# A change to a kernel

A Trainium2 kernel in Tile. Each change is traced through the code before it is run; then its result is given, and at the end why.

## The inputs

From the reference program:

~~~python
kernel_name = 'mk_adaln_ffn_d4_seqx_r8_c55d27'
~~~

The reference program's inputs, by name, type and shape:

~~~text
x: float32 [64, 32, 512]
itok_B_3_7: int32 [64]
itok_B_2_6: int32 [64]
itok_Bx16_0_63: int32 [64, 16]
itok_B_207_1644: int32 [64]
itok_B_0_30: int32 [64]
L0_cond_weight: float32 [8, 512, 512]
L0_ffn_gate_w: float32 [512, 8]
L0_ffn_up_w: float32 [512, 1024]
L0_ffn_down_w: float32 [1024, 512]
L0_ffn_fc1_w: float32 [512, 256]
L0_ffn_fc2_w: float32 [256, 512]
L0_ffn_expert_w: float32 [256, 256]
L0_ffn_ln_gamma: float32 [512]
L0_ffn_ln_beta: float32 [512]
L1_cond_W_gate: float32 [1376, 512]
L1_cond_W_up: float32 [1376, 512]
L1_cond_W_down: float32 [512, 1376]
L1_cond_A_gate: float32 [1, 16, 16, 512]
L1_cond_B_gate: float32 [1, 16, 1376, 16]
L1_cond_A_up: float32 [1, 16, 16, 512]
L1_cond_B_up: float32 [1, 16, 1376, 16]
L1_cond_A_down: float32 [1, 16, 16, 1376]
L1_cond_B_down: float32 [1, 16, 512, 16]
L1_ffn_W_base: float32 [512, 512]
L1_ffn_b_base: float32 [512]
L1_ffn_W_gate: float32 [8, 512]
L1_ffn_W_thr: float32 [1, 512]
L1_ffn_b_thr: float32 [1]
L1_ffn_A: float32 [8, 16, 512]
L1_ffn_B: float32 [8, 512, 16]
L2_cond_Wq: float32 [4096, 512]
L2_cond_Wk: float32 [1024, 512]
L2_cond_Wv: float32 [1024, 512]
L2_cond_Wo: float32 [512, 4096]
L2_cond_q_norm_w: float32 [128]
L2_cond_k_norm_w: float32 [128]
L2_cond_k_cache: float32 [64, 32, 8, 128]
L2_cond_v_cache: float32 [64, 32, 8, 128]
L2_ffn_W_base: float32 [512, 512]
L2_ffn_b_base: float32 [512]
L2_ffn_W_router: float32 [8, 512]
L2_ffn_A: float32 [8, 16, 512]
L2_ffn_B: float32 [8, 512, 16]
L3_cond_weights: float32 [32, 32, 32]
L3_ffn_W: float32 [512, 512]
L3_ffn_bias: float32 [512]
L3_ffn_A: float32 [16, 16, 512]
L3_ffn_Bf: float32 [16, 512, 16]
L3_ffn_coeffs: float32 [16]
L3_ffn_scales: float32 [16]
~~~

## The kernel

This version passes the check below. Parts that the changes do not touch are left out, as marked.

~~~python
from contextlib import ExitStack, nullcontext
from functools import partial
import numpy as np
import concourse.bacc as bacc
import concourse.bass as bass
import concourse.tile as tile
from concourse import mybir
from concourse.bass import ds
from concourse.bass_utils import run_bass_kernel_spmd
from concourse.masks import make_identity
F32 = mybir.dt.float32
I32 = mybir.dt.int32
# ... lines 13 to 16 left out
PSUM = bass.MemoryType.PSUM
DRAM = bass.MemoryType.DRAM
P = 128
B, S, D = 64, 32, 512
NT = B * S // P
SEQ = P // S
KC = D // P
F1 = 1376
FC = [(o, min(P, F1 - o)) for o in range(0, F1, P)]
HQ, HK, HD = 32, 8, 128
# ... lines 27 to 29 left out
HKP = HK // HALVES
HQP = HQ // HALVES
# ... lines 32 to 36 left out
TWO_PI_HI = 6.28125
TWO_PI_LO = float(2 * np.pi - TWO_PI_HI)
ROUND = 12582912.0
PI_BELOW = 3.1415925
class Common:
# ... lines 42 to 48 stand in the diff
        self.minus_half = pool.tile([P, 2 * HK], F32, name="minus_half")
        self.nc.gpsimd.memset(self.minus_half, -0.5)
    def on_pe(self, ins):
        if self.last_pe is not None:
            self.tc.add_manual_dep(
                ins.ins, self.last_pe,
# ... lines 55 to 67 stand in the diff
        return t
    def numbers(self, src, n, **kw):
        nc = self.nc
        with self.tc.issue_after(self.last_load) if self.last_load else nullcontext():
            _, values = nc.values_load_multi_w_load_instructions(
                src, engines=[mybir.EngineType.SP], min_val=0, max_val=n - 1, **kw)
        return values
    def load_by(self, dst, src):
        with self.tc.issue_after(self.last_load) if self.last_load else nullcontext():
            self.last_load = self.nc.sync.dma_start(dst, src).ins
    def row(self, pool, name):
        src = self.a[name]
        n = src.shape[-1]
        return self.load(pool, name + "_row", [P, n], src.to_broadcast([P, n]))
    def chunks(self, pool, name, k=None):
        src = self.a[name]
        return self.load(pool, name, [P, src.shape[0] // P, src.shape[1]],
                         src.rearrange("(k p) n -> p k n", p=P))
    def transposed(self, psum, tag, src, dst, n=KC):
        nc = self.nc
        pt = psum.tile([P, n, P], F32, tag=tag, name="transposed")
        for c in range(n):
            nc.tensor.transpose(pt[:, c, :], src[:, c * P:(c + 1) * P], self.ident)
        nc.scalar.copy(dst, pt)
    def accumulate(self, out, pairs):
        for i, (lhsT, rhs) in enumerate(pairs):
            self.nc.tensor.matmul(out, lhsT, rhs, start=i == 0, stop=i == len(pairs) - 1)
# ... lines 95 to 107 stand in the diff
    INT, LAT, NE = 1024, 256, 8
    G = 4
    N = G * P
# ... lines 111 to 124 stand in the diff
                              a["xT"][:, g * N:(g + 1) * N].rearrange("(k p) n -> p k n", p=P))
            nc.sync.dma_start(xT[:, k, :], a["xT"][k * P:(k + 1) * P, g * N:(g + 1) * N])
        def pieces(pool, name):
            src = a[name]
            t = pool.tile([P, src.shape[0] // P, src.shape[1]], F32, name=name)
# ... lines 130 to 138 left out
        numbers = fp.tile([1, B], I32, name="numbers")
        nc.vector.tensor_copy(numbers, bounded)
        xTs = [tx.tile([P, KC, N], F32, name="xT") for _ in range(2)]
        sets = fp.tile([P, KC, n_sets, D], F32, name="sets")
        for k in range(KC):
            for g, xT in enumerate(xTs):
                transposed_x(g, k, xT)
# ... lines 146 to 153 stand in the diff
        fc2 = c.chunks(wp, "fc2_0")
        gamma, beta = c.row(wp, "gamma0"), c.row(wp, "beta0")
        def sets_of(g, *engines):
            _, ids = nc.values_load_multi_w_load_instructions(
                numbers[0:1, SEQ * G * g:SEQ * G * (g + 1)], engines=engines,
# ... lines 159 to 176 stand in the diff
        def part(out, pairs, first, last):
# ... lines 178 to 228 stand in the diff
                r = tp.tile([P, 1], F32, name="routed_by")
                nc.vector.tensor_tensor(r, top[:, 0:1], top[:, 1:2], ALU.add)
                self.routed = tp.tile([P, LAT], F32, name="routed")
# ... lines 232 to 238 stand in the diff
                pt = ps.tile([P, n, P], F32, tag="tr", name="transposed")
                for m in range(n):
                    c.on_pe(nc.tensor.transpose(pt[:, m, :], self.routed[:, m * P:(m + 1) * P], c.ident))
                self.eT = tp.tile([P, n, P], F32, name="eT")
                nc.scalar.copy(self.eT, pt)
            def last(self):
                part(self.pd, [(self.eT[:, m, :], fc2[:, m, :]) for m in range(LAT // P)], False, True)
                stats = tp.tile([P, nc.vector.BN_STATS_DIM], F32, name="stats")
                nc.vector.bn_stats(stats, self.pd)
                mv = tp.tile([P, nc.vector.BN_AGGR_DIM], F32, name="mv")
                nc.vector.bn_aggr(mv, stats)
                rstd = tp.tile([P, 1], F32, name="rstd")
                nc.vector.tensor_scalar(rstd, mv[:, 1:2], 1e-5, None, ALU.add)
                c.inverse_root(rstd, 1)
                z = tp.tile([P, D], F32, name="z")
                nc.vector.tensor_scalar(z, self.pd, mv[:, 0:1], rstd, ALU.subtract, ALU.mult)
                nc.gpsimd.tensor_tensor(z, z, gamma, ALU.mult)
# ... lines 256 to 274 stand in the diff
            for t in range(G):
# ... lines 276 to 289 stand in the diff
    w = []
    def rows():
        w.append(pool.tile([P, 4, D // 2], F32, name="blocks", bufs=2))
        for n, block in enumerate(blocks):
            c.load_by(w[0][:, n, :], block)
    def add():
        t = pool.tile([P, 4, D // 2], F32, name="sums")
        (b11, b12, b21, b22), (t1, t2, t3, t4) = ([v[:, n, :] for n in range(4)] for v in (w[0], t))
        nc.gpsimd.tensor_tensor(t1, b12, b11, ALU.subtract)
        nc.gpsimd.tensor_tensor(t3, b22, b12, ALU.subtract)
        nc.gpsimd.tensor_tensor(t2, b22, t1, ALU.subtract)
        nc.gpsimd.tensor_tensor(t4, b21, t2, ALU.subtract)
        c.last_sum = nc.gpsimd.dma_start(dst, t).ins
    return rows, add
def column_blocks(a, h, g):
    if g == 0:
        return [a[n][:, h * D:(h + 1) * D] for n in ("WkT", "WvT")]
    at = (h * HKP + 2 * (g - 1)) * D
    return [a["WqT"][:, at + n * D:at + (n + 1) * D] for n in range(2)]
def all_sums(c, pool, sums):
    a, H = c.a, D // 2
    for h in range(HALVES):
        for g in range(GB):
            left, right = column_blocks(a, h, g)
            for k in range(KC // 2):
                for n in range(2):
                    q = slice(n * H, (n + 1) * H)
                    yield sum_up(c, pool, [w[(k + KC // 2 * i) * P:(k + KC // 2 * i + 1) * P, q]
                                           for i in range(2) for w in (left, right)],
                                 sums["in", h][:, g, :, k, q])
        for k in range(HQP // 2):
# ... lines 321 to 327 stand in the diff
    NE, R = 8, 16
    NFC = len(FC)
    NS = SEQ * G
    n_cat = NE * R + NE + 1
    n_sets = a["A1x"].shape[0]
    K2 = KC // 2
    AHEAD = 7
    with ExitStack() as ctx:
        rp = ctx.enter_context(tc.tile_pool(name="l1_first_halves", bufs=1))
        aps = [ctx.enter_context(tc.tile_pool(name=f"l1_gathered{i}", bufs=1)) for i in range(2)]
        xp = ctx.enter_context(tc.tile_pool(name="l1_x", bufs=4))
        gup = ctx.enter_context(tc.tile_pool(name="l1_gate_up", bufs=1))
        wp = ctx.enter_context(tc.tile_pool(name="l1_weights", bufs=1))
        wdp = ctx.enter_context(tc.tile_pool(name="l1_down", bufs=AHEAD))
        gp = ctx.enter_context(tc.tile_pool(name="l1_group", bufs=1))
        tp = ctx.enter_context(tc.tile_pool(name="l1_tile", bufs=2))
        sum_p = ctx.enter_context(tc.tile_pool(name="l1_sums", bufs=1))
        ps = ctx.enter_context(tc.tile_pool(name="l1_psum", bufs=1, space=PSUM))
        ids = c.load(kp, "ids1", [P, NT // G], a["ids1"], I32)
# ... lines 347 to 350 left out
        rows = kp.tile([P, NT // G], I32, name="rows")
# ... lines 352 to 362 left out
        def product(out, lhsT, rhs, start, stop, more=False):
            c.on_pe(nc.tensor.matmul(out, lhsT, rhs, start=start, stop=stop, skip_group_check=more))
        class Group:
            def __init__(self, g):
                self.g = g
                self.h, self.po = [None] * G, [None] * G
                self.a, self.b, self.c, self.part, self.first, self.wd = {}, {}, {}, {}, {}, []
            def load_x(self):
                self.xs = [xp.tile([P, D], F32, name="xt") for _ in range(G)]
# ... lines 372 to 388 left out
                    self.xT = gp.tile([P, KC, N], F32, name="xT")
# ... lines 390 to 433 left out
            def block(self, f, m, out, start=False):
                o, w = FC[f]
                for k in range(K2):
                    product(out[:w, :P], blocks[m][:, k, o:o + w], self.lhs[m][:, k, :],
                            start and k == 0, k == K2 - 1, more=not start)
# ... lines 439 to 445 left out
            def kept(self, f, name, src):
                w = FC[f][1]
                t = tp.tile([P, P], F32, name=name)
                nc.scalar.copy(t[:w], src[:w, :P])
                self.part[f][name] = t
# ... lines 451 to 474 left out
                self.up = tp.tile([P, 2, P], F32, name="up", bufs=1)
# ... lines 476 to 513 left out
                    self.pz = [ps.tile([P, 2, N], F32, tag=tag, bufs=2, name="pz") for tag in "ab"]
# ... lines 515 to 564 left out
            def turn(self, t):
                pt = ps.tile([P, P], F32, tag="lo", name="hwT_ps")
                c.on_pe(nc.tensor.transpose(pt, self.h[t].rearrange("p e r -> p (e r)"), c.ident))
                self.h[t] = tp.tile([P, P], F32, name="hwT")
                nc.scalar.copy(self.h[t], pt)
            def out(self, t):
                product(self.po[t], self.h[t], wB, False, True)
# ... lines 572 to 583 stand in the diff
        nc.vector.tensor_scalar(nb_thr, nb_thr, -1.0, None, ALU.mult)
        b11, b21, b12, b22 = [w[:, k * K2:(k + 1) * K2, :] for w in (wg, wu) for k in range(2)]
        t = gup.tile([P, 3, K2, F1], F32, name="sums_gate_up")
        blocks = {1: b11, 2: b21, 3: b22, 4: b12, 5: t[:, 0], 6: t[:, 1], 7: t[:, 2]}
        def sums_of(f):
# ... lines 589 to 591 left out
            v11, v21, v12, v22, t1, t2, t3 = (v[:, :, o:o + w] for v in
# ... lines 593 to 691 left out
    for name, turn in (("cos", 0.25), ("sin", 0.0)):
# ... lines 693 to 708 left out
        with tc.tile_pool(name="l2_setup", bufs=1) as scratch:
# ... lines 710 to 739 left out
def attention(c, known, x_in, y_part, y_out, sums, tail):
# ... lines 741 to 743 left out
    with ExitStack() as outer:
        xp = outer.enter_context(tc.tile_pool(name="l2_x", bufs=1))
        wk = outer.enter_context(tc.tile_pool(name="l2_work", bufs=1))
        kp = outer.enter_context(tc.tile_pool(name="l2_fixed", bufs=1))
        op = outer.enter_context(tc.tile_pool(name="l2_weights", bufs=1))
        ctx = outer.enter_context(ExitStack())
        cp = ctx.enter_context(tc.tile_pool(name="l2_cache", bufs=2, side="right"))
        qp = ctx.enter_context(tc.tile_pool(name="l2_tile", bufs=2, side="right"))
        ps = ctx.enter_context(tc.tile_pool(name="l2_psum", bufs=1, space=PSUM))
        cos, sin, rows, lens = known.cos, known.sin, known.rows, known.lens
# ... lines 754 to 763 left out
        def part(out, pairs, first, last):
            for i, (lhsT, rhs) in enumerate(pairs):
                c.on_pe(nc.tensor.matmul(out, lhsT, rhs, start=first and i == 0,
                                         stop=last and i == len(pairs) - 1))
# ... lines 768 to 823 left out
        K2 = KC // 2
        def wp_tile(name="wp", tag="wp", **kw):
# ... lines 826 to 838 left out
            def __init__(self, n):
                self.h = steps[2 * n][0]
                self.T = [steps[2 * n + i][1] for i in range(2)]
                self.c, self.qT, self.kT, self.v, self.tabs = {}, {}, {}, {}, {}
            def load(self):
                self.xt = [c.load(xp, "xt", [P, D], x_in(T), bufs=2) for T in self.T]
# ... lines 845 to 855 left out
                    self.xT = xp.tile([P, 2, KC, P], F32, name="xT")
# ... lines 857 to 876 left out
                acc = ps.tile([P, D], F32, tag="mm", bufs=2, name="pq" if g else "pkv")
# ... lines 878 to 909 left out
        H = D // 2
        KH = HQP // 2
        QH = KH // 2
# ... lines 913 to 927 left out
            def __init__(self, n):
                self.h, self.n = steps[2 * n][0], n
                self.T = [steps[2 * n + i][1] for i in range(2)]
# ... lines 931 to 953 left out
                    self.acc = ps.tile([P, D], F32, tag="mm", bufs=2, name="py")[:, :H]
# ... lines 955 to 1004 left out
        def turned(i):
            pr = prs[i % 3]
            pt = transposes("pt", "prT_ps", [pr[:, n * P:(n + 1) * P] for n in range(n_c)])
            prT = wk.tile([P, n_c, P], F32, name="prT")
            last_prT.append(nc.scalar.copy(prT, pt).ins)
            return prT
# ... lines 1011 to 1085 left out
        for _ in range(8):
# ... lines 1087 to 1093 left out
        held = []
# ... lines 1095 to 1143 left out
        for s, (h, T) in enumerate(steps):
# ... lines 1145 to 1151 left out
            if s % 2 == 0:
# ... lines 1153 to 1159 left out
                if not last_pair:
# ... lines 1161 to 1176 left out
                    for g in range(GB):
                        for m, i in zip(p.ORDER, ats[g]):
                            at(i, partial(p.product, g, m), partial(later.append, next_wp))
                            if g and m != 1 and m != 5 and m != 6:
                                at(i, partial(put_off, s * 2 * per + i + 1 + WAIT[m], waiting))
# ... lines 1182 to 1244 left out
class Tail:
    NE, R = 8, 16
    def __init__(self, c):
        self.c = c
    def between(self, x_in, y_in, x_out):
        self.x_in, self.y_in, self.x_out = x_in, y_in, x_out
        return self
    def numbers(self, pool):
        c, nc, a = self.c, self.c.nc, self.c.a
        self.by = c.load(pool, "coeffs3", [P, 2], a["coeffs3"])
# ... lines 1255 to 1257 left out
        ids = c.load(pool, "ids3", [P, NT], a["ids3"], I32)
# ... lines 1259 to 1262 left out
        self.rows = pool.tile([P, NT], I32, name="rows3")
        nc.vector.tensor_copy(self.rows, rows_f)
        self.own = c.load(pool, "own3", [P, SEQ], a["own3"])
    def weights(self, x_pool, work_pool, pool, pair):
# ... lines 1267 to 1279 left out
        def last():
            self.w3_pairs = square("W3T")
            self.w3 = [t[:, k, :] for t in self.w3_pairs for k in range(2)]
        def low_rank():
# ... lines 1284 to 1286 left out
            for k in range(0, KC, 2):
                t = work_pool.tile([P, REP, HD], F32, name="cat2", tag="swapped", bufs=2)
                t = t.rearrange("p h d -> p (h d)")[:, :2 * n].rearrange("p (k n) -> p k n", n=n)
                c.load_by(t, src[:, k:k + 2, :])
                self.cat += [t[:, 0, :], t[:, 1, :]]
            self.wB = work_pool.tile([P, REP, HD], F32, name="B2", tag="squares").rearrange("p h d -> p (h d)")
            c.load_by(self.wB, a["B2"])
# ... lines 1294 to 1302 stand in the diff
            self.c.nc.vector.tensor_scalar(self.B3[:, n, :], self.B3[:, n, :], self.by[:, n:n + 1],
                                           None, ALU.mult)
    def fold(self, psum, m):
        c, nc = self.c, self.c.nc
        pw = psum.tile([P, D], F32, tag="mm", bufs=2, name="pw")
        for n in range(2):
            c.on_pe(nc.tensor.matmul(pw, self.A3[:, n, m * P:(m + 1) * P], self.B3[:, n, :],
                                     start=n == 0, stop=n == 1))
        nc.vector.tensor_tensor(self.w3[m], pw, self.w3[m], ALU.add)
    def run(self):
        c, tc, nc, a = self.c, self.c.tc, self.c.nc, self.c.a
        NE, R, K2, H = self.NE, self.R, KC // 2, D // 2
        PAIRS = NT // 2
        HALF = (slice(0, H), slice(H, D))
        with ExitStack() as ctx:
            ip = ctx.enter_context(tc.tile_pool(name="l3_in", bufs=2, side="right"))
            xp = ctx.enter_context(tc.tile_pool(name="l3_x", bufs=5, side="right"))
            fp = ctx.enter_context(tc.tile_pool(name="l3_sums", bufs=1, side="right"))
# ... lines 1321 to 1327 stand in the diff
                                             stop=last and i == len(pairs) - 1, skip_group_check=more))
            def copy_sums(ws, name):
                lo, hi = ws
                b11, b12, b21, b22 = lo[:, :, :H], lo[:, :, H:], hi[:, :, :H], hi[:, :, H:]
                t = fp.tile([P, 3, K2, H], F32, name=name)
                t1, t2, t3 = (t[:, n] for n in range(3))
                dve.tensor_tensor(t1, b12, b11, ALU.subtract)
                dve.tensor_tensor(t3, b22, b12, ALU.subtract)
# ... lines 1336 to 1339 left out
            class Plain:
                def __init__(self, tags, xT, w, updated):
                    self.po = [ps.tile([P, D], F32, tag=tags[t], name="po") for t in range(2)]
                    self.xT, self.w, self.updated = xT, w, updated
                def sums(self):
                    return iter(())
                def step(self, t, u):
                    part(self.po[t], [(self.xT[:, t, k, :], self.w[k // K2][:, k % K2, :]) for k in (2 * u, 2 * u + 1)],
                         u == 0, u == 1 and not self.updated)
                def update(self, t, lhsT, rhs):
                    part(self.po[t], [(lhsT, rhs)], False, True)
                def result(self, t, out, x):
                    dve.tensor_tensor(out, self.po[t], x, ALU.add)
            class Blocks:
                def __init__(self, tags, xT, w, outs, xs, updated):
                    self.tags, self.xT, self.w, self.outs, self.xs, self.updated = tags, xT, w, outs, xs, updated
                def sums(self):
                    x11, x12, x21, x22 = [self.xT[:, t, k * K2:(k + 1) * K2, :] for t in range(2) for k in range(2)]
                    s = tp.tile([P, 4, K2, P], F32, name="block_sums")
                    s1, s2, s3, s4 = [s[:, i] for i in range(4)]
                    self.lhs = {1: x11, 2: x12, 3: s4, 4: x22, 5: s1, 6: s2, 7: s3}
                    return iter([partial(dve.tensor_tensor, *v) for v in
                                 ((s1, x21, x22, ALU.add), (s2, s1, x11, ALU.subtract),
# ... lines 1363 to 1369 stand in the diff
                def p(self, m):
                    bank = {1: 0, 6: 0, 7: 0, 4: 0, 2: 1, 5: 2, 3: 2}[m]
                    first = m in (1, 2, 5)
                    if m == 1:
                        self.acc = [ps.tile([P, D], F32, tag=tag, name="acc") for tag in self.tags]
                    out = self.acc[bank][:, :H]
                    part(out, [(self.lhs[m][:, k, :], self.w[m][:, k, :]) for k in range(K2)], first, True, not first)
# ... lines 1377 to 1384 left out
                def update(self, t, lhsT, rhs):
                    for u in range(2):
                        bank, at = {(0, 0): (1, 0), (0, 1): (2, 0), (1, 0): (0, 0), (1, 1): (1, 1)}[t, u]
                        part(self.acc[bank][:, HALF[at]], [(lhsT, rhs[:, HALF[u]])], False, True, True)
                def result(self, t, out, x):
# ... lines 1390 to 1393 left out
                    else:
                        dve.tensor_tensor(out[:, HALF[0]], a_[:, :H], x[:, HALF[0]], ALU.add)
                        if self.updated:
                            dve.tensor_tensor(self.v5, b_[:, H:], self.v5, ALU.add)
                        dve.tensor_tensor(out[:, HALF[1]], out[:, HALF[1]], self.v5, ALU.add)
            def load(T):
                t = tiles[T]
                t["y"] = c.load(ip, "y", [P, D], self.y_in(T), bufs=3)
                t["x"] = c.load(xp, "x", [P, D], self.x_in(T))
                sel = t["sel"] = xp.tile([P, S], F32, name="sel")
# ... lines 1404 to 1410 stand in the diff
                pt = ps.tile([P, KC, P], F32, tag=tag, name="yT_ps")
                for k in range(KC):
# ... lines 1413 to 1436 stand in the diff
                                  ALU.is_equal, ALU.mult)
                dve.tensor_tensor(e[:, 0, :], e[:, 0, :], e[:, 1, :], ALU.add)
# ... lines 1439 to 1455 stand in the diff
            def low_rank(T):
# ... lines 1457 to 1462 stand in the diff
                t["mix"] = mix.rearrange("p j d -> p (j d)")
            def mixed(T, tag="tr"):
                t = tiles[T]
                pz = ps.tile([P, KC, P], F32, tag=tag, name="pz")
                for k in range(KC):
# ... lines 1468 to 1486 stand in the diff
                load(T)
            turn(0)
            turn(1, "h")
            base_w = copy_sums(self.base, "base_sums")
            for T in range(2, 4):
                load(T)
            order = (1, 5, 2, 6, 3, 7, 4)
# ... lines 1494 to 1501 stand in the diff
                    for _ in range(count):
# ... lines 1503 to 1511 stand in the diff
                next_of(base, 2)
                if n:
                    mixed(2 * old + 1)
                    if n == 1:
                        w3_w = copy_sums(self.w3_pairs, "w3_sums")
                    w = lasts[old] = last_of(old)
                    sums = w.sums()
                    next_of(sums)
                    last = iter([partial(w.p, m) for m in (1, 2, 5, 6, 3, 7, 4)])
                else:
# ... lines 1522 to 1527 stand in the diff
                    turn(2 * n + 2)
                next_of(last, 2)
# ... lines 1530 to 1559 stand in the diff
        dram = ctx.enter_context(tc.tile_pool(name="scratch", bufs=1, space=DRAM))
        def scratch(name):
            tiles = [dram.tile([P, D], F32, name=f"{name}_{t}") for t in range(NT)]
            return lambda t: tiles[t]
        def rows(name):
            return lambda t: a[name][t * P:(t + 1) * P, :]
        x = rows("x")
        for n in layers:
# ... lines 1568 to 1570 left out
            if n != 0 and n == next(m for m in layers if m):
                kp = ctx.enter_context(tc.tile_pool(name="known", bufs=1))
                last = Tail(c)
                last.numbers(kp)
                known = Known(c, kp)
                sums = {}
                for h in range(HALVES):
# ... lines 1578 to 1587 stand in the diff
    p = np.arange(P)
    f32 = np.float32
    def low_rank(b):
        return T(b, (0, 2, 1)).reshape(-1, b.shape[1])
    def per_row(ids, n):
        return T(np.repeat(ids, n).reshape(-1, P))
    i = {k: np.asarray(v) for k, v in i.items()}
# ... lines 1595 to 1598 left out
    first = [i[f"L1_cond_A_{n}"][0] for n in ("gate", "up", "down")]
    first = np.concatenate(first + [np.zeros((*first[0].shape[:2], -F1 % P), f32)], axis=2)
    first = T(first.reshape(*first.shape[:2], -1, P), (0, 3, 1, 2))
# ... lines 1602 to 1653 left out
~~~

## The check

Each version is built for the chip and then run in the instruction-level simulator with its race detector on. The run must end, and the outputs must be finite and agree with the reference within bounds. A version can fail by a data race, a semaphore race, a deadlock, NaN or inf, wrong values, a read of memory that it has not written, or a refusal by the build. The simulator fills memory that was never written with NaN and refuses most reads of bytes that still belong to an earlier tile. Tile gives a tile its slot at its first write; tiles of one tag take their slots in the order in which the code first writes them, while other ready work may be reordered; a deadlock over slots is found when the kernel is built. The race detector takes semaphore waits and drains, with what follows from them, as order. Queue order serves between TensorE's matmuls and transposes, except in the row-tile case below; on another engine it does not order a compute instruction's write after an earlier compute instruction's read, whatever the distance. It also counts as data races, when nothing orders them, two engines on one PSUM bank and 32-partition quadrant, reads included; two matmuls from different row tiles of one tiling mode into one bank and quadrant; and two Pool instructions in which different Q7 cores both read or both write the same 16 partitions, the cores being counted from each operand's start partition. A wait on an engine's compute instruction covers its earlier compute instructions. Most reads of SBUF or PSUM bytes last written under another tensor's name are refused, padding included.

## Change 1, to the kernel above

~~~diff
--- before.py
+++ after.py
@@ -42,7 +42,7 @@
     def __init__(self, ctx, tc, a):
         self.tc, self.nc, self.a = tc, tc.nc, a
         self.last_load = self.last_sum = None
-        self.last_pe = self.last_dve = None
+        self.last_pe = None
         pool = ctx.enter_context(tc.tile_pool(name="common", bufs=1))
         self.ident = pool.tile([P, P], F32, name="ident")
         make_identity(self.nc, self.ident)
@@ -55,13 +55,6 @@
                 mybir.DependencyInfo(mybir.DependencyClass.NoSync, mybir.DependencyReason.DATA),
                 reason="order on TensorE")
         self.last_pe = ins.ins.name
-    def on_dve(self, ins):
-        if self.last_dve is not None:
-            self.tc.add_manual_dep(
-                ins.ins, self.last_dve,
-                mybir.DependencyInfo(mybir.DependencyClass.NoSync, mybir.DependencyReason.DATA),
-                reason="order on VectorE")
-        self.last_dve = ins.ins.name
     def load(self, pool, name, shape, src, dtype=F32, **kw):
         t = pool.tile(shape, dtype, name=name, **kw)
         self.nc.sync.dma_start(t, src)
@@ -95,13 +88,17 @@
     def inverse_root(self, t, n):
         self.nc.gpsimd.tensor_tensor(t, t, self.minus_half[:, :n], ALU.pow)
 class Ordered:
-    def __init__(self, c):
-        self.c = c
+    def __init__(self, c, engine):
+        self.tc, self.engine, self.last = c.tc, engine, None
     def __getattr__(self, name):
         def call(*args, **kw):
-            ins = getattr(self.c.nc.vector, name)(*args, **kw)
-            self.c.on_dve(ins)
-            return ins
+            ins = getattr(self.engine, name)(*args, **kw).ins
+            if self.last is not None:
+                self.tc.add_manual_dep(
+                    ins, self.last,
+                    mybir.DependencyInfo(mybir.DependencyClass.NoSync, mybir.DependencyReason.DATA),
+                    reason="order on an engine")
+            self.last = ins.name
         return call
 def layer0(c, x_in, x_out):
     tc, nc, a = c.tc, c.nc, c.a
@@ -111,14 +108,14 @@
     n_sets = a["cond0T"].shape[0]
     with ExitStack() as ctx:
         fp = ctx.enter_context(tc.tile_pool(name="l0_first", bufs=1))
-        sp = ctx.enter_context(tc.tile_pool(name="l0_seq_weights", bufs=3))
+        sp = ctx.enter_context(tc.tile_pool(name="l0_seq_weights", bufs=2))
         tx = ctx.enter_context(tc.tile_pool(name="l0_transposed_x", bufs=2))
         up_p = ctx.enter_context(tc.tile_pool(name="l0_up", bufs=1))
         wp = ctx.enter_context(tc.tile_pool(name="l0_weights", bufs=1))
         xp = ctx.enter_context(tc.tile_pool(name="l0_x", bufs=2))
         gp = ctx.enter_context(tc.tile_pool(name="l0_group", bufs=2))
         tp = ctx.enter_context(tc.tile_pool(name="l0_tile", bufs=2))
-        ps = ctx.enter_context(tc.tile_pool(name="l0_psum", bufs=2, space=PSUM))
+        ps = ctx.enter_context(tc.tile_pool(name="l0_psum", bufs=1, space=PSUM))
         def transposed_x(g, k, xT=None):
             if k is None:
                 return c.load(tx, "xT", [P, KC, N],
@@ -146,8 +143,8 @@
             for e in range(n_sets):
                 nc.sync.dma_start(sets[:, k, e, :], a["cond0T"][e, k * P:(k + 1) * P, :])
         up = pieces(up_p, "up0")
-        fc1T = c.chunks(fp, "fc1T_0")
-        expert = c.chunks(fp, "expert0")
+        fc1T = [c.load(tp, "fc1T", [P, D], a["fc1T_0"][k * P:(k + 1) * P, :], tag="z") for k in range(LAT // P)]
+        expert = c.load(xp, "expert", [P, LAT // P, LAT], a["expert0"].rearrange("(k p) n -> p k n", p=P), tag="xt")
         latent = wp.tile([P, KC, LAT + NE], F32, name="latent")
         nc.sync.dma_start(latent[:, :, LAT:], a["gate0"].rearrange("(k p) n -> p k n", p=P))
         down = pieces(wp, "down0")
@@ -159,18 +156,20 @@
                 min_val=0, max_val=n_sets - 1,
                 skip_runtime_bounds_check_because="numbers holds them between the bounds")
             return ids
-        def step(py, xT, ids, t, k, by):
-            w = sp.tile([P, SEQ, D], F32, name="w")
+        def rows(ids, t, k, by, dve=nc.vector, act=nc.scalar, early=False):
+            w = gp.tile([P, SEQ, D], F32, name="w", tag="yT") if early else sp.tile([P, SEQ, D], F32, name="w")
             for j in range(SEQ):
-                (nc.vector.tensor_copy if j < by else nc.scalar.copy)(
+                (dve.tensor_copy if j < by else act.copy)(
                     w[:, j, :], sets[:, k, ds(ids[SEQ * t + j], 1), :].rearrange("p a o -> p (a o)"))
+            return w
+        def tile_product(py, xT, w, t, k):
             for j in range(SEQ):
                 q = slice(S * j, S * j + S)
                 c.on_pe(nc.tensor.matmul(
                     py[q, :], xT[:, k, t * P + S * j:t * P + S * j + S], w[:, j, :],
                     start=k == 0, stop=k == KC - 1))
-        def turned(yT, t, y):
-            pt = ps.tile([P, KC, P], F32, tag="tr", name="transposed")
+        def turned(yT, t, y, tag="tr"):
+            pt = ps.tile([P, KC, P], F32, tag=tag, name="transposed")
             for k in range(KC):
                 c.on_pe(nc.tensor.transpose(pt[:, k, :], y[:, k * P:(k + 1) * P], c.ident))
             nc.scalar.copy(yT[:, :, t * P:(t + 1) * P], pt)
@@ -178,51 +177,128 @@
             for i, (lhsT, rhs) in enumerate(pairs):
                 c.on_pe(nc.tensor.matmul(out, lhsT, rhs, start=first and i == 0,
                                          stop=last and i == len(pairs) - 1))
+        def block(out, w, x, first):
+            for k in range(K2):
+                c.on_pe(nc.tensor.matmul(out, w[:, k, :], x[:, k, :], start=first and k == 0, stop=k == K2 - 1,
+                                         skip_group_check=not first))
         def accumulators():
-            return [ps.tile([P, D], F32, tag=f"y{t}", bufs=1, name="py") for t in range(G)]
-        def products(g, xT):
-            ids, pys = sets_of(g, mybir.EngineType.DVE), accumulators()
-            for k in range(KC):
-                for t in range(G):
-                    step(pys[t], xT, ids, t, k, SEQ)
-                    yield pys
+            return [ps.tile([P, D], F32, tag=f"y{t}", name="py") for t in range(G)]
+        class First:
+            def __init__(self, g):
+                self.ids, self.xT, self.pys, self.filled = sets_of(g, *BOTH), None, None, []
+                self.todo = iter([(k, t) for k in range(KC) for t in range(G)])
+            def fill(self, dve, act):
+                for _ in range(2):
+                    at = next(self.todo, None)
+                    if at:
+                        self.filled.append((rows(self.ids, at[1], at[0], SEQ - 1, dve, act), *at))
+            def form(self):
+                if self.pys is None:
+                    self.pys = accumulators()
+                for w, k, t in self.filled:
+                    tile_product(self.pys[t], self.xT, w, t, k)
+                self.filled = []
         def copied(py, t):
             y = tp.tile([P, D], F32, name="y")
             (nc.scalar.copy if t % 2 else nc.vector.tensor_copy)(y, py)
             return y
-        ids = [sets_of(g, mybir.EngineType.DVE, mybir.EngineType.Activation) for g in range(2)]
-        pys = accumulators() + [ps.tile([P, D], F32, tag=("tr", "mm")[t // 2], name="py") for t in range(G)]
+        BOTH = mybir.EngineType.DVE, mybir.EngineType.Activation
+        K2, H, FH = KC // 2, N // 2, INT // P // 2
+        hTs = {}
+        b11, b12, b21, b22 = [up[:, k * K2:(k + 1) * K2, n * D:(n + 1) * D] for k in range(2) for n in range(2)]
+        t_up = up_p.tile([P, 3, K2, D], F32, name="up_sums")
+        blocks = {1: b11, 2: b21, 3: b22, 4: b12, 5: t_up[:, 0], 6: t_up[:, 1], 7: t_up[:, 2]}
+        def up_sums(f, dve=nc.vector):
+            v11, v12, v21, v22, t1, t2, t3 = (v[:, :, f * P:(f + 1) * P] for v in
+                                              (b11, b12, b21, b22, t_up[:, 0], t_up[:, 1], t_up[:, 2]))
+            dve.tensor_tensor(t1, v12, v11, ALU.subtract)
+            dve.tensor_tensor(t3, v22, v12, ALU.subtract)
+            dve.tensor_tensor(t2, v22, t1, ALU.subtract)
+            dve.tensor_tensor(v12, v21, t2, ALU.subtract)
+        class Up:
+            def __init__(self, g):
+                self.g, self.done, self.held = g, 0, None
+                self.dve, self.act = nc.vector, nc.scalar
+            def sums(self):
+                x11, x12, x21, x22 = [yTs[self.g][:, k * K2:(k + 1) * K2, t * H:(t + 1) * H]
+                                      for t in range(2) for k in range(2)]
+                s = tx.tile([P, 4, K2, H], F32, name="y_sums", tag="xT")
+                s1, s2, s3, s4 = [s[:, i] for i in range(4)]
+                nc.vector.tensor_tensor(s1, x21, x22, ALU.add)
+                nc.vector.tensor_tensor(s2, s1, x11, ALU.subtract)
+                nc.vector.tensor_tensor(s3, x11, x21, ALU.subtract)
+                nc.vector.tensor_tensor(s4, x12, s2, ALU.subtract)
+                self.x = {1: x11, 2: x12, 3: s4, 4: x22, 5: s1, 6: s2, 7: s3}
+            def kept(self, name, src):
+                t = tp.tile([P, H], F32, name=name, bufs=1)
+                self.act.copy(t, src)
+                return t
+            def squared(self, v):
+                self.act.activation(v, v, AF.Relu)
+                self.act.activation(v, v, AF.Square)
+            def p(self, f, m):
+                if self.done == 0:
+                    hTs[self.g] = gp.tile([P, INT // P, N], F32, name="hT", tag="hT", bufs=1)
+                self.done += 1
+                h = [hTs[self.g][:, f + FH * n, :] for n in range(2)]
+                w = blocks[m][:, :, f * P:(f + 1) * P]
+                if m == 1:
+                    self.a = ps.tile([P, D], F32, tag="a", name="acc_a")[:, :H]
+                elif m == 2:
+                    self.b = ps.tile([P, D], F32, tag="b", name="acc_b")
+                elif m == 5:
+                    self.c = ps.tile([P, D], F32, tag="c", name="acc_c")[:, :H]
+                out = {2: self.b[:, :H], 4: self.b[:, H:]}[m] if m in (2, 4) else self.c if m in (3, 5) else self.a
+                block(out, w, self.x[m], m in (1, 2, 5))
+                if m == 1:
+                    self.v1 = self.kept("v1", out)
+                    if self.held is not None:
+                        self.squared(self.held)
+                elif m == 5:
+                    self.v5 = self.kept("v5", out)
+                elif m == 6:
+                    self.v6 = self.kept("v6", out)
+                elif m == 2:
+                    self.dve.tensor_tensor(h[0][:, :H], out, self.v1, ALU.add)
+                elif m == 3:
+                    self.dve.tensor_tensor(h[1][:, :H], out, self.v6, ALU.add)
+                elif m == 7:
+                    self.v7 = self.kept("v7", out)
+                    self.dve.tensor_tensor(h[1][:, H:], out, self.v5, ALU.add)
+                    self.squared(h[1])
+                elif m == 4:
+                    self.dve.tensor_tensor(h[0][:, H:], out, self.v7, ALU.add)
+                    self.held = h[0]
+                    if f == FH - 1:
+                        self.squared(h[0])
+        ids = [sets_of(g, *BOTH) for g in range(2)]
+        pys = accumulators() + [ps.tile([P, D], F32, tag=("tr", "a", "b", "c")[t], name="py") for t in range(G)]
         for k in range(KC):
             for t in range(2 * G):
-                step(pys[t], xTs[t // G], ids[t // G], t % G, k, 3 - t % 2)
+                w = rows(ids[t // G], t % G, k, 3 - t % 2, early=t % 4 > 1)
+                tile_product(pys[t], xTs[t // G], w, t % G, k)
         yTs = [gp.tile([P, KC, N], F32, name="yT") for _ in range(2)]
         second = gp.tile([P, INT // P, N], F32, name="second", tag="hT", bufs=1)
         for n in range(G):
             (nc.vector.tensor_copy if n % 2 else nc.scalar.copy)(second[:, n, :], pys[G + n])
         for t in range(G):
-            turned(yTs[0], t, copied(pys[t], t))
+            turned(yTs[0], t, copied(pys[t], t), ("tr", "c")[t % 2])
+        ups = [Up(0)]
+        ups[0].sums()
+        up_sums(0)
         for t in range(G):
-            turned(yTs[1], t, second[:, t, :])
+            turned(yTs[1], t, second[:, t, :], ("tr", "c")[t % 2])
         def latent_rows(m):
             pl = ps.tile([P, LAT], F32, tag="tr", name="pfe")
-            part(pl, [(fc1T[:, k, m * P:(m + 1) * P], expert[:, k, :]) for k in range(LAT // P)], True, True)
+            part(pl, [(fc1T[k][:, m * P:(m + 1) * P], expert[:, k, :]) for k in range(LAT // P)], True, True)
             nc.scalar.copy(latent[:, m, :LAT], pl)
-        hTs = {}
-        def features(g, f):
-            if f == 0:
-                hTs[g] = gp.tile([P, INT // P, N], F32, name="hT", tag="hT", bufs=1)
-            ph = ps.tile([P, N], F32, tag="mm", name="ph")
-            part(ph, [(up[:, k, f * P:(f + 1) * P], yTs[g][:, k, :]) for k in range(KC)], True, True)
-            h = hTs[g][:, f, :]
-            nc.scalar.activation(h, ph, AF.Relu)
-            nc.vector.tensor_tensor(h, h, ph, ALU.mult)
         class Tile:
             def __init__(self, T):
                 self.T, self.g = T, T // G
                 self.q = slice(T % G * P, (T % G + 1) * P)
             def choose(self):
                 self.xt = c.load(xp, "xt", [P, D], x_in(self.T))
-                pl = ps.tile([P, LAT + NE], F32, tag="tr", name="pl")
+                pl = ps.tile([P, LAT + NE], F32, tag="a", name="pl")
                 part(pl, [(yTs[self.g][:, k, self.q], latent[:, k, :]) for k in range(KC)], True, True)
                 top = tp.tile([P, 8], F32, name="top")
                 nc.vector.max(top, pl[:, LAT:])
@@ -232,7 +308,7 @@
                 nc.scalar.activation(self.routed, pl[:, :LAT], AF.Copy, scale=r)
             def shared(self, fs):
                 if 0 in fs:
-                    self.pd = ps.tile([P, D], F32, tag="mm", name="pd")
+                    self.pd = ps.tile([P, D], F32, tag=("b", "c", "b", "y2")[self.T % G], name="pd")
                 part(self.pd, [(hTs[self.g][:, f, self.q], down[:, f, :]) for f in fs], 0 in fs, False)
             def turn(self):
                 n = LAT // P
@@ -256,19 +332,28 @@
                 nc.gpsimd.tensor_tensor(self.xt, self.xt, beta, ALU.add)
                 nc.vector.tensor_tensor(z, z, self.xt, ALU.add)
                 nc.sync.dma_start(x_out(self.T), z)
-        for m in range(KC):
-            features(0, m)
-            latent_rows(m)
+        order = (1, 5, 6, 2, 7, 3, 4)
+        ups[0].dve, ups[0].act = Ordered(c, nc.vector), Ordered(c, nc.scalar)
+        for f in range(FH):
+            if f + 1 < FH:
+                up_sums(f + 1, ups[0].dve)
+            for m in order:
+                ups[0].p(f, m)
+            latent_rows(f)
         groups = NT // G
         tiles = [Tile(T) for T in range(NT)]
-        done = {0: KC}
+        more = None
         for g in range(groups):
             xT = transposed_x(g + 1, None) if 0 < g < groups - 1 else None
-            more = iter(()) if xT is None else products(g + 1, xT)
-            for f in range(done.get(g, 0), INT // P):
-                features(g, f)
-                for _ in range(3 if f in (1, 4) else 2):
-                    pys = next(more, None)
+            up_ = ups[g]
+            up_.dve, up_.act = Ordered(c, nc.vector), Ordered(c, nc.scalar)
+            if xT is not None:
+                more.xT = xT
+            for i in range(up_.done, FH * 7):
+                if i % 7 in (2, 5) and xT is not None:
+                    more.form()
+                    more.fill(up_.dve, up_.act)
+                up_.p(i // 7, order[i % 7])
             tiles[G * g].choose()
             if xT is not None:
                 yTs.append(gp.tile([P, KC, N], F32, name="yT"))
@@ -276,14 +361,23 @@
                 tile_ = tiles[G * g + t]
                 tile_.shared(range(INT // P // 2))
                 if xT is not None:
-                    turned(yTs[g + 1], t, copied(pys[t], t))
+                    turned(yTs[g + 1], t, copied(more.pys[t], t))
+                if t + 1 == G and g + 1 < groups:
+                    ups.append(Up(g + 1))
+                    ups[g + 1].sums()
+                    if g + 2 < groups:
+                        more = First(g + 2)
+                        more.fill(nc.vector, nc.scalar)
+                if tile_.T == NT - 1:
+                    tile_.turn()
                 tile_.shared(range(INT // P // 2, INT // P))
-                tile_.turn()
+                if tile_.T < NT - 1:
+                    tile_.turn()
                 if t + 1 < G:
                     tiles[G * g + t + 1].choose()
                 elif g + 1 < groups:
-                    features(g + 1, 0)
-                    done[g + 1] = 1
+                    for m in order[:2]:
+                        ups[g + 1].p(0, m)
                 tile_.last()
 def sum_up(c, pool, blocks, dst):
     nc = c.nc
@@ -321,7 +415,7 @@
             rows = [(h * HQP + n * HQP // 2 + k) * HD for n in range(2)]
             yield sum_up(c, pool, [a["WoT"][at:at + HD, n * H:(n + 1) * H] for at in rows for n in range(2)],
                          sums["out", h][:, k])
-def layer1(c, kp, x_in, x_out, sums):
+def layer1(c, kp, x_in, x_out, x_biased, sums):
     tc, nc, a = c.tc, c.nc, c.a
     G = 2
     N = G * P
@@ -572,12 +666,14 @@
                 o = tp.tile([P, D], F32, name="o")
                 nc.vector.tensor_tensor(o, self.po[t], self.xs[t], ALU.add)
                 nc.sync.dma_start(x_out(G * self.g + t), o)
+                nc.gpsimd.tensor_tensor(self.xs[t], o, bias2, ALU.add)
+                nc.sync.dma_start(x_biased(G * self.g + t), self.xs[t])
         groups = [Group(g) for g in range(NT // G)]
         groups[0].load_x()
         groups[0].load_firsts("x")
         groups[0].load_seconds()
         wg, wu = c.chunks(gup, "gate1T"), c.chunks(gup, "up1T")
-        bias = c.row(wp, "bias1")
+        bias, bias2 = c.row(wp, "bias1"), c.row(wp, "bias2")
         wcat, wbase = c.chunks(wp, "cat1"), c.chunks(wp, "base1T")
         wB = c.load(wp, "B1", [P, D], a["B1"])
         nb_thr = c.row(wp, "b_thr1")
@@ -1294,9 +1390,8 @@
         def base():
             self.base = square("base2T")
         def biases():
-            self.bias = {n: x_pool.tile([P, D], F32, name=n, tag="xt", bufs=2) for n in ("bias2", "bias3")}
-            for n, t in self.bias.items():
-                c.load_by(t, a[n].to_broadcast([P, D]))
+            self.bias3 = x_pool.tile([P, D], F32, name="bias3", tag="xt", bufs=2)
+            c.load_by(self.bias3, a["bias3"].to_broadcast([P, D]))
         return updates, last, low_rank, base, biases
     def scaled(self):
         for n in range(2):
@@ -1321,7 +1416,7 @@
             tp = ctx.enter_context(tc.tile_pool(name="l3_tile", bufs=2, side="right"))
             ps = ctx.enter_context(tc.tile_pool(name="l3_psum", bufs=1, space=PSUM))
             tiles = [{} for _ in range(NT)]
-            dve = Ordered(c)
+            dve, act = Ordered(c, nc.vector), Ordered(c, nc.scalar)
             def part(out, pairs, first, last, more=False):
                 for i, (lhsT, rhs) in enumerate(pairs):
                     c.on_pe(nc.tensor.matmul(out, lhsT, rhs, start=first and i == 0,
@@ -1363,7 +1458,7 @@
                                   (s4, x12, s2, ALU.subtract), (s3, x11, x21, ALU.subtract))])
                 def kept(self, src, t, u):
                     v = tp.tile([P, H], F32, name=f"kept{t}{u}")
-                    nc.scalar.copy(v, src)
+                    act.copy(v, src)
                     if t == 0:
                         nc.gpsimd.tensor_tensor(v, v, self.xs[t][:, HALF[u]], ALU.add)
                     return v
@@ -1404,7 +1499,6 @@
                 nc.gpsimd.indirect_dma_start(
                     out=sel, out_offset=None, in_=a["cond3"],
                     in_offset=bass.IndirectOffsetOnAxis(ap=self.rows[:, T:T + 1], axis=0))
-                nc.gpsimd.tensor_tensor(t["x"], t["x"], self.bias["bias2"], ALU.add)
             yTs, zTs = {}, {}
             def turn(T, tag="tr"):
                 t = tiles[T]
@@ -1413,24 +1507,28 @@
                     c.on_pe(nc.tensor.transpose(pt[:, k, :], t["y"][:, k * P:(k + 1) * P], c.ident))
                 if T % 2 == 0:
                     yTs[T // 2] = ip.tile([P, 2, KC, P], F32, name="yT")
-                nc.scalar.copy(yTs[T // 2][:, T % 2], pt)
+                act.copy(yTs[T // 2][:, T % 2], pt)
             def choose(T):
                 t = tiles[T]
                 ph = ps.tile([P, NE * R + NE], F32, tag="h", name="ph")
                 part(ph, [(yTs[T // 2][:, T % 2, k, :], self.cat[k]) for k in range(KC)], True, True)
                 h = ip.tile([P, NE * R + NE], F32, name="h")
-                nc.scalar.copy(h, ph)
+                act.copy(h, ph)
                 logits = h[:, NE * R:]
                 top = ip.tile([P, 8], F32, name="top")
                 dve.max(top, logits)
                 d = ip.tile([P, 2], F32, name="d")
-                nc.scalar.activation(d[:, 0:1], top[:, 0:1], AF.Exp, bias=top[:, 1:2], scale=-1.0)
+                act.activation(d[:, 0:1], top[:, 0:1], AF.Exp, bias=top[:, 1:2], scale=-1.0)
                 at = ip.tile([P, 8], U32, name="at")
                 dve.max_index(at, top, logits)
                 at_f = ip.tile([P, 8], F32, name="at_f")
                 dve.tensor_copy(at_f, at)
                 e = ip.tile([P, 2, NE], F32, name="e")
                 dve.tensor_scalar(e[:, 0, :], self.iota8, at_f[:, 0:1], None, ALU.is_equal)
+                t["chosen"] = h, d, at_f, e
+            def weigh(T):
+                t = tiles[T]
+                h, d, at_f, e = t["chosen"]
                 dve.tensor_scalar(d[:, 1:2], d[:, 0:1], 1.0, 0.5, ALU.add, ALU.mult)
                 dve.reciprocal(d[:, 1:2], d[:, 1:2])
                 dve.tensor_scalar(e[:, 1, :], self.iota8, at_f[:, 1:2], d[:, 0:1],
@@ -1439,17 +1537,17 @@
                 dve.tensor_scalar(e[:, 0, :], e[:, 0, :], d[:, 1:2], None, ALU.mult)
                 t["hw"] = ip.tile([P, NE, R], F32, name="hw")
                 dve.tensor_tensor(t["hw"], h[:, :P].rearrange("p (e r) -> p e r", e=NE),
-                                        e[:, 0, :].unsqueeze(2).to_broadcast([P, NE, R]), ALU.mult)
+                                  e[:, 0, :].unsqueeze(2).to_broadcast([P, NE, R]), ALU.mult)
             def low_turn(T):
                 t = tiles[T]
                 pt = ps.tile([P, P], F32, tag="h", name="hwT_ps")
                 c.on_pe(nc.tensor.transpose(pt, t["hw"].rearrange("p e r -> p (e r)"), c.ident))
                 t["hwT"] = tp.tile([P, P], F32, name="hwT")
-                nc.scalar.copy(t["hwT"], pt)
+                act.copy(t["hwT"], pt)
             def base_of(n):
                 ts = tiles[2 * n:2 * n + 2]
                 for t in ts:
-                    t["x3"] = tp.tile([P, D], F32, name="x3", bufs=4)
+                    t["x3"] = tp.tile([P, D], F32, name="x3", bufs=6)
                 if n == 0:
                     return Plain("ab", yTs[n], self.base, True)
                 return Blocks("abc", yTs[n], base_w, [t["x3"] for t in ts], [t["x"] for t in ts], True)
@@ -1457,6 +1555,8 @@
                 t = tiles[T]
                 bases[T // 2].update(T % 2, t["hwT"], self.wB)
                 bases[T // 2].result(T % 2, t["x3"], t["x"])
+            def own_mix(T):
+                t = tiles[T]
                 mix = tp.tile([P, SEQ, S], F32, name="mix")
                 dve.tensor_tensor(mix, t["sel"].unsqueeze(1).to_broadcast([P, SEQ, S]),
                                         self.own.unsqueeze(2).to_broadcast([P, SEQ, S]), ALU.mult)
@@ -1468,19 +1568,19 @@
                     part(pz[:, k, :], [(t["x3"][:, k * P:(k + 1) * P], t["mix"])], True, True)
                 if T % 2 == 0:
                     zTs[T // 2] = tp.tile([P, 2, KC, P], F32, name="zT")
-                nc.scalar.copy(zTs[T // 2][:, T % 2], pz)
-                nc.gpsimd.tensor_tensor(t["x3"], t["x3"], self.bias["bias3"], ALU.add)
+                act.copy(zTs[T // 2][:, T % 2], pz)
+                nc.gpsimd.tensor_tensor(t["x3"], t["x3"], self.bias3, ALU.add)
             def last_of(n):
                 ts = tiles[2 * n:2 * n + 2]
                 for t in ts:
                     t["out"] = tp.tile([P, D], F32, name="out", bufs=4)
                 if n == PAIRS - 1:
-                    return Plain("de", zTs[n], self.w3_pairs, False)
+                    return Plain("ab", zTs[n], self.w3_pairs, False)
                 return Blocks("def", zTs[n], w3_w, [t["out"] for t in ts], [t["x3"] for t in ts], False)
             def stored(T):
                 t = tiles[T]
                 lasts[T // 2].result(T % 2, t["out"], t["x3"])
-                nc.scalar.dma_start(self.x_out(T), t["out"])
+                nc.sync.dma_start(self.x_out(T), t["out"])
                 t.clear()
             bases, lasts = {}, {}
             for T in range(2):
@@ -1494,8 +1594,7 @@
             for n in range(PAIRS):
                 old = n - 1
                 b = bases[n] = base_of(n)
-                for add in b.sums():
-                    add()
+                base_sums = b.sums()
                 base = iter([partial(b.p, m) for m in order] if n else
                             [partial(b.step, t, u) for t in range(2) for u in range(2)])
                 def next_of(steps, count=1):
@@ -1503,9 +1602,16 @@
                         f = next(steps, None)
                         if f:
                             f()
+                next_of(base_sums, 2)
+                if n:
+                    for t in range(2):
+                        own_mix(2 * old + t)
                 choose(2 * n)
                 next_of(base)
+                next_of(base_sums, 2)
                 choose(2 * n + 1)
+                for t in range(2):
+                    weigh(2 * n + t)
                 next_of(base)
                 if n:
                     mixed(2 * old)
@@ -1522,6 +1628,9 @@
                     last = sums = iter(())
                 next_of(base, 2)
                 next_of(sums, 3)
+                if n > 1:
+                    for t in range(2):
+                        stored(2 * (n - 2) + t)
                 next_of(last, 2)
                 next_of(base)
                 if n + 1 < PAIRS:
@@ -1530,30 +1639,27 @@
                 low_turn(2 * n)
                 next_of(last, 2)
                 low_turn(2 * n + 1)
+                low_rank(2 * n)
                 if n + 1 == PAIRS:
                     next_of(last)
-                for t in range(2):
-                    low_rank(2 * n + t)
+                low_rank(2 * n + 1)
                 next_of(last)
                 if n + 1 < PAIRS:
                     turn(2 * n + 3)
-                if n:
-                    stored(2 * old)
-                    stored(2 * old + 1)
                 for T in (2 * n + 4, 2 * n + 5):
                     if T < NT:
                         load(T)
             n = PAIRS - 1
-            mixed(2 * n)
+            for t in range(2):
+                own_mix(2 * n + t)
+                mixed(2 * n + t, ("tr", "h")[t])
+            for t in range(2):
+                stored(2 * (n - 1) + t)
             w = lasts[n] = last_of(n)
-            for u in range(2):
-                w.step(0, u)
-                if u == 0:
-                    mixed(2 * n + 1, "h")
-            stored(2 * n)
-            for u in range(2):
-                w.step(1, u)
-            stored(2 * n + 1)
+            for t in range(2):
+                for u in range(2):
+                    w.step(t, u)
+                stored(2 * n + t)
 def emit(tc, a, layers=(0, 1, 2)):
     with ExitStack() as ctx:
         c = Common(ctx, tc, a)
@@ -1578,10 +1684,11 @@
                     sums["in", h] = dram.tile([P, GB, 4, KC // 2, D], F32, name=f"in_sums{h}")
                     sums["out", h] = dram.tile([P, HQP // 2, 4, D // 2], F32, name=f"out_sums{h}")
             if n == 1:
-                layer1(c, kp, x, out, sums)
+                x_biased = scratch("x_biased")
+                layer1(c, kp, x, out, x_biased, sums)
             elif n == 2:
                 y_part, y = scratch("y_part"), scratch("y")
-                attention(c, known, x, y_part, y, sums, last.between(x, y, out))
+                attention(c, known, x, y_part, y, sums, last.between(x_biased, y, out))
             x = out
 def laid_out(i):
     T = np.transpose
~~~

### Trace

1. Hunks in diff order.
 - `Common`: `last_dve` and `on_dve` go. `Ordered` now takes an engine, keeps its own chain, and returns nothing.
 - layer0 pools: `sp` has bufs 3→2 and `ps` has bufs 2→1.
 - `fc1T` becomes two `[P, D]` tiles in `tp` tag "z". `expert` moves to `xp` tag "xt".
 - `step` splits into `rows` and `tile_product`. Early rows use `gp` tag "yT". `turned` takes a tag.
 - `block`, `First`, `up_sums` and `Up` are new: seven products per f, in PSUM tags "a", "b", "c". New SBUF tiles are `t_up`, `y_sums` (tag "xT") and v1, v5, v6, v7. `features` goes.
 - `Tile`: `pl` is in "a"; `pd` is in b, c, b, y2. The group loop runs `p(f, m)` over `order = (1, 5, 6, 2, 7, 3, 4)`.
 - layer1: `bias2` row and the `x_biased` store. Tail: `bias2` dropped, `act` chain, `weigh`, `own_mix`, `x3` bufs 6, later `stored`, last pair in "ab", stores on sync.
 - emit: `x_biased` passed to layer1 and to the tail.

2. `Ordered`. `getattr(self.engine, name)(*args, **kw).ins` yields the instruction, and `self.last = ins.name` matches what `add_manual_dep` took before. Is the lost return value used? The printed users (`partial(dve.tensor_tensor, *v)`, `act.copy(v, src)`, `dve.max`) discard it. The attributes `tc`, `engine` and `last` are set on the instance, so `__getattr__` is not reached for them. No fault in the printed lines.

3. PSUM banks of layer0. Tags are y0..y3, tr, a, b, c, each with bufs 1 and at most 2 KiB per partition: 8 banks, the whole of PSUM. The initial pys[4..7] sit in tr, a, b, c. `second` copies them out before `turned(..., ("tr","c")[t % 2])` writes tr or c. In group 1, y2 is `more.pys[2]`, copied at t = 2; `pd` for T = 7 takes y2 at t = 3, later in code. The next `form` comes after `tile_.last()`. The slot sequence can advance.

4. Borrowed SBUF slots. `fc1T` is 512 floats in "z" and is last read by `latent_rows(3)`, before the first `z`. `expert` is 2·256 = 512 floats in "xt", likewise last read there. Early `w` is 4·512 floats, the size of `yT`, and each is consumed by its `tile_product` before `yTs` is written. `y_sums` is 4·2·256 = 2048 floats, the size of `xT`. xTs[0] and xTs[1] are finished when `ups[0].sums()` writes. In group 1 the slots hold y_sums(1) and xT(2), and y_sums(0) is finished by then. Two slots suffice.

5. `First` counts. `todo` has 16 entries. `First(2)` fills 2 in group 0. Group 1 starts at i = 2 (`done` = 2) and forms at i = 2, 5, 9, 12, 16, 19, 23, 26: 8 forms of 2 make 16, so every k reaches its stop. Two `w` tiles are live at most, matching `sp` bufs 2. Complete.

6. Algebra of `Up`. The weights are b11, b12, b21, b22 over (k, n), with t1 = b12−b11, t3 = b22−b12, t2 = b22−t1, and b12 overwritten by b21−t2. `up_sums(f)` precedes the products of f. The x blocks run over (t, k).
 - m=1: a = P1, v1 = P1.
 - m=5: c = P5, v5 = P5.
 - m=6: a = P1+P6, v6 holds it.
 - m=2: b[:, :H] = P2, h[0][:, :H] = P2+P1 = C11.
 - m=7: a = P1+P6+P7, v7 holds it, h[1][:, H:] = a+P5 = C22.
 - m=3: c = P5+P3, h[1][:, :H] = c+v6 = C12.
 - m=4: b[:, H:] = P4, h[0][:, H:] = P4+v7 = C21.
 For m=4 in bank b, the m=2 start cleared the bank's bits on all four quadrants. The Trainium skill (PSUM) says a matmul without the first flag overwrites where the bit is clear, so k=0 overwrites and k=1 adds. The sums are right before the nonlinearity.

7. Where is the nonlinearity applied? h[0] is put in `self.held` at m=4, when both halves exist, and squared at the next m=1, or at once for f = 3. For h[1], the m=7 branch writes `h[1][:, H:]` and then calls `self.squared(h[1])`, whose first instruction is `self.act.activation(v, v, AF.Relu)` over all 512 columns. The left half comes only from `self.dve.tensor_tensor(h[1][:, :H], out, self.v6, ALU.add)` in the m=3 branch. Does m=3 precede m=7? `order` is 1, 5, 6, 2, 7, 3, 4: m=7 is fifth and m=3 sixth. It does not.

8. First trip, g=0, f=0. `hTs[0]` is a new [P, 8, 512] tile in tag "hT", bufs 1. h[1] is chunk 4. By m=7 the writes to this tile are h[0][:, :256] and h[1][:, 256:]. The Relu reads chunk 4, columns 0..255, which no instruction has written in this tile. The earlier tenant of the slot is `second`, filled only in chunks 0..3 by `second[:, n, :]` for n < 4; chunk 4 was not written there either. Could scheduling put the m=3 write ahead? That write comes later in code and is tracked as a write after the Relu and Square reads, so it must wait. Both engines also run in `Ordered` chains. The bad read occurs on every schedule.

9. Consequence beyond the read. After m=3, h[1][:, :256] holds raw C12 and nothing squares it: `held` is only h[0]. For each group, chunks 4..7 of the first 256 tokens would enter `down` without the nonlinearity. Values would be wrong even if the read passed. The middle trip (f=1, chunk 5) and the last (f=3, chunk 7) repeat it. In groups 1 to 3 the slot holds the earlier group's hT bytes.

10. Remaining places, briefly. Layer1 reads `self.xs[t]` for `o`, then Pool overwrites it with o + bias2; the dependency is tracked. The tail loads that through `x_in`. `stored` for pair n−2 runs before pair n+1's tiles, so x3 of at most three pairs is live, and the 6 buffers given suffice. At the last pair `Plain("ab")` follows the last base results in code. Layer0 space changes by t_up +12 KiB, kept tiles +4, sp −8, fc1T and expert −6: +2 KiB. The totals cannot be formed from the printed lines.

11. Weighing. The fault in steps 7 and 8 is certain, and is met in layer0's first f. The wrong values of step 9 come later. A space refusal has no printed support. The forecast is a refused read of never-written SBUF at the first Relu on h[1]; a NaN finding would be the same event under another report.

Verdict before the run: it reads memory that it has not written, or goes out of bounds (chance of passing: 3 in 100).

### Result

The version read memory that it had not written, or went out of bounds.

~~~text
RuntimeError: Attempt to read data for sbuf tensor hT_633 (id: 64) accessed memory that's partially uninitialized
~~~

## Trying a fix

Steps 7 and 8 found it: `hT_633` is the first `hT` tile, and the partially uninitialized read is the Relu that m=7 issues over `h[1]` before m=3 fills columns 0 to 255. Squaring in the m=3 branch also cures step 9.

~~~diff
--- before.py
+++ after.py
@@ -263,8 +263,8 @@
                 elif m == 3:
                     self.dve.tensor_tensor(h[1][:, :H], out, self.v6, ALU.add)
+                    self.squared(h[1])
                 elif m == 7:
                     self.v7 = self.kept("v7", out)
                     self.dve.tensor_tensor(h[1][:, H:], out, self.v5, ALU.add)
-                    self.squared(h[1])
                 elif m == 4:
                     self.dve.tensor_tensor(h[0][:, H:], out, self.v7, ALU.add)
~~~

Both halves of `h[1]` are written when the moved Relu and Square read them, once for each f, and `order` stays as it is. No tile, bank or byte of space is added. On ScalarE the pair follows the v7 copy and waits only for the m=3 sum, so no cycle arises. The remaining risk is a later fault that the stop in layer0 hid, most likely in the tail's delayed `stored`. Chance of passing: 88 in 100.

The patched version passed the check.

The run confirms the cure, in the simulator only; it was not run on a chip. No part of the change is given up. `h[0]` is squared only after m = 4, so it needs no mending. The forecast's "waits only for the m=3 sum" is too narrow: in groups 1 and 2, for f = 0 to 2, `more.fill` puts two ScalarE copies between the v7 copy and that Relu; at f = 3 `todo` is used up.

## Why change 1 failed

The check states the deciding rule: a read of bytes must follow their write. Which write comes first follows from `order` and the branches of `p`. Before the change, `features` was safe: its Relu wrote the whole chunk from the finished `ph`, and the multiply came after.

A chip would give wrong values too (not run): the raw sums of m = 3 would reach `down` without the nonlinearity.

The trace in hindsight. Step 7 decided it by comparing the places of m = 7 and m = 3 in `order`; step 8 identified the unwritten columns. The wrong values of step 9 share the cause, and the patched version does not have them. That version keeps the rest of the change, so its pass also settles, for the simulator, the borrowed slots of step 4, the 8 forms of step 5, the tail of step 10, and whether the space total that step 10 could not form fits.

To carry over. When a product is split into blocks that finish at different steps, check against the actual step order that any operation that reads the whole result, in place or not, comes after the write of its last block.
